# A change to a kernel

A Trainium2 kernel in raw Bass. Each change is traced through the code before it is run; then its result is given, and at the end why.

## The inputs

The reference program's inputs, by name, type and shape:

~~~text
dense_ctx: float32 [2048, 16]
ids: int32 [2048, 32]
tbl_0: float32 [125000, 16]
tbl_1: float32 [12500, 16]
tbl_2: float32 [1000, 16]
tbl_3: float32 [1250, 16]
tbl_4: float32 [12500, 16]
tbl_5: float32 [1000, 16]
tbl_6: float32 [1250, 16]
tbl_7: float32 [12500, 16]
tbl_8: float32 [1250, 16]
tbl_9: float32 [12500, 16]
tbl_10: float32 [1250, 16]
tbl_11: float32 [1250, 16]
tbl_12: float32 [1250, 16]
tbl_13: float32 [125000, 16]
tbl_14: float32 [1250, 16]
tbl_15: float32 [12500, 16]
tbl_16: float32 [12500, 16]
tbl_17: float32 [125000, 16]
tbl_18: float32 [12500, 16]
tbl_19: float32 [1250, 16]
tbl_20: float32 [1000, 16]
tbl_21: float32 [12500, 16]
tbl_22: float32 [1000, 16]
tbl_23: float32 [125000, 16]
tbl_24: float32 [12500, 16]
tbl_25: float32 [125000, 16]
tbl_26: float32 [12500, 16]
tbl_27: float32 [1250, 16]
tbl_28: float32 [12500, 16]
tbl_29: float32 [1000, 16]
tbl_30: float32 [125000, 16]
tbl_31: float32 [125000, 16]
W_top1: float32 [208, 512]
b_top1: float32 [512]
W_top2: float32 [512, 256]
b_top2: float32 [256]
W_top3: float32 [256, 1]
L0_rec_W0: float32 [32, 32, 64]
L0_rec_W1: float32 [32, 64, 64]
L0_rec_W2: float32 [32, 64, 64]
~~~

## The kernel

This version passes the check below.

~~~python
import concourse.bass as bass
from concourse import mybir
from contextlib import ExitStack
F32 = mybir.dt.float32
I32 = mybir.dt.int32
ALU = mybir.AluOpType
ACT = mybir.ActivationFunctionType
AX = mybir.AxisListType
P = 128
B, M, D, H = 2048, 32, 16, 64
NLAYER = 3
TILES = B // P
STEPS = 2 * TILES
CH = 512
DC = CH // P
COLS = 2 * CH
QUAD = 32
FB = 8
WIN = 8
ROWS = P + FB
ROWS_DMAS = 5
TCOLS = D * P
A_TILES = 4
B_TILES = WIN - A_TILES
GROUPS = ((0, 2), (2, 2))
NA, NB_ = 3, 2
POOL_TILES = {1: (0, 2), 2: (4, 4)}
POOL_SLOT = {1: 4, 2: 0}
SLOT_TILES = 2
NSLOT = 4
SLOTS = {0: (("c", 0, 2), ("c", 2, 2)),
         1: (("x", 0, 2), ("x", 2, 2), ("x", 4, 2), ("x", 6, 2), ("s", 2, 2), ("s", 4, 2), ("s", 6, 2)),
         2: (("x", 0, 2), ("x", 2, 2), ("x", 4, 2), ("x", 6, 2), ("s", 0, 2), ("s", 2, 2))}
X_SLOTS = 4
TR_SLOT = {1: 5, 2: 2}
TURN = {0: 1, 2: 2, **{s: (s + 3) // 2 for s in range(3, STEPS - 4, 2)}}
IDS = 4
F1, F2 = 512, 256
NB = B // CH
ORDER = [(0, 0), (0, 1)]
for _s in range(STEPS + 1):
    ORDER += [(1, _s)] if _s < STEPS else []
    ORDER += [(0, _s + 1)] if 1 <= _s < STEPS - 1 else []
    ORDER += [(2, _s - 1)] if _s >= 1 else []
RUN = {run: n for n, run in enumerate(ORDER)}
FIRST_SLOT = {run: sum(len(SLOTS[layer]) for layer, _ in ORDER[:n]) for n, run in enumerate(ORDER)}
def x_slots_end(layer, s):
    return FIRST_SLOT[layer, s] + X_SLOTS
def slots_end(layer, s):
    return FIRST_SLOT[layer, s] + len(SLOTS[layer])
def turned(s):
    return 1 + sum(at < s for at in TURN)
def row_field(r):
    return r % FB + FB * (r // QUAD % (M // FB))
PARTNER_BLOCKS = tuple((g, lo, hi, shift) for g in range(P // QUAD)
                       for lo, hi, shift in ((0, g, 0), (g, P // QUAD, 1)) if lo < hi)
def partner_row(p):
    g, i, u = p // QUAD, p // FB % (QUAD // FB), p % FB
    return QUAD * i + FB + u - (i >= g)
def cin(nc, dense_t, ids, tables, w_top1, b_top1, w_top2, b_top2, w_top3, w0_pair, w0_swap,
        w0_own, w1, w2, rows_dram, z_dram, out):
    ctx = ExitStack()
    with ctx:
        def sb(name, shape, dt=F32):
            return ctx.enter_context(nc.sbuf_tensor(name, shape, dt))
        def ps(name, shape):
            return ctx.enter_context(nc.psum_tensor(name, shape, F32))
        def sem(name):
            return ctx.enter_context(nc.semaphore(name))
        ident = sb("ident", [P, P])
        ids_sb = sb("ids_sb", [P, IDS, M], I32)
        emb = [sb(f"emb{q}", [P, M, D]) for q in range(2)]
        x0t = sb("x0t", [P, M // FB, P])
        partner = sb("partner", [P, 2, CH])
        squares = sb("squares", [M, 2, CH])
        rep_a = [sb(f"rep_a{n}", [P, A_TILES, COLS]) for n in range(NA)]
        rep_b = [sb(f"rep_b{n}", [P, B_TILES, COLS]) for n in range(NB_)]
        slots = [sb(f"slot{n}", [P, 2, SLOT_TILES, CH]) for n in range(NSLOT)]
        pool_prod = {layer: sb(f"pool_prod{layer}", [P, 2, n, CH]) for layer, (_, n) in POOL_TILES.items()}
        x_sb = {layer: sb(f"x_sb{layer}", [P, 2, CH]) for layer in (1, 2)}
        s_sb = {layer: sb(f"s_sb{layer}", [P, 2, CH]) for layer in (1, 2)}
        relu01 = sb("relu01", [P, P, D])
        relu2 = sb("relu2", [P, P, D])
        z01 = sb("z01", [P, P])
        z2 = sb("z2", [P, P])
        w0_sb = sb("w0_sb", [P, A_TILES, H])
        w0_own_sb = sb("w0_own_sb", [M, H])
        w12_sb = [sb(f"w{n}_sb", [P, 2 * WIN, H]) for n in (1, 2)]
        b1_sb = sb("b1_sb", [P, F1 // P])
        b2_sb = sb("b2_sb", [P, F2 // P])
        wt3 = sb("wt3", [P, F2 // P])
        w0_swap_sb = relu2[:, :, :].rearrange("p b d -> p (b d)")[:, 0:A_TILES * H]\
            .rearrange("p (t k) -> p t k", k=H)
        flat = [rep_a[n][:, :, :].rearrange("p a b -> p (a b)") for n in range(NA)]
        z_all = flat[2][:, 0:2 * B].rearrange("p (l n) -> p l n", l=2)
        flat_b = rep_b[0][:, :, :].rearrange("p a b -> p (a b)")
        wt1 = [flat_b[:, F1 * n:F1 * (n + 1)] for n in range(2)]
        wt2 = flat_b[:, 2 * F1:2 * F1 + 4 * F2].rearrange("p (t n) -> p t n", t=F1 // P)
        h1 = [flat[n // 2][:, 2 * B // 2 * (n % 2):2 * B // 2 * (n % 2 + 1)].rearrange("p (t c) -> p t c", t=F1 // P)
              for n in range(NB)]
        h2 = [pool_prod[2][:, :, :, :].rearrange("p c t n -> p (c t) n")[:, 2 * n:2 * n + 2, :] for n in range(NB)]
        y_sb = x_sb[1][:, 0, :]
        acc = [ps(f"acc{n}", [P, CH]) for n in range(2)]
        x_ps = ps("x_ps", [P, 2, CH])
        s_ps = ps("s_ps", [P, 2, CH])
        tr = ps("tr", [P, 2, CH])
        partner_ps = [s_ps if s == 1 else tr for s in range(STEPS)]
        mlp_banks = [bank[:, c, :] for bank in (tr, x_ps, s_ps) for c in range(2)]
        ids_in = [sem(f"ids_in{n}") for n in range(IDS)]
        weights_in = sem("weights_in")
        w0_in = sem("w0_in")
        w0_summed = sem("w0_summed")
        ident_made = sem("ident_made")
        gathered = [sem(f"gathered{q}") for q in range(2)]
        transposed = sem("transposed")
        x0t_ready = sem("x0t_ready")
        rows_stored = sem("rows_stored")
        partner_in = sem("partner_in")
        partner_shown = sem("partner_shown")
        squared = sem("squared")
        rep_a_in = [[sem(f"rep_a{n}_in{g}") for g in range(len(GROUPS))] for n in range(NA)]
        rep_b_in = [[sem(f"rep_b{n}_in{g}") for g in range(len(GROUPS))] for n in range(NB_)]
        slot_full = sem("slot_full")
        slot_used = sem("slot_used")
        pool_full = {layer: sem(f"pool_full{layer}") for layer in (1, 2)}
        pool_used = {layer: sem(f"pool_used{layer}") for layer in (1, 2)}
        x_kept = {layer: sem(f"x_kept{layer}") for layer in (1, 2)}
        s_kept = {layer: sem(f"s_kept{layer}") for layer in (1, 2)}
        x_ready = {layer: sem(f"x_ready{layer}") for layer in (1, 2)}
        s_ready = {layer: sem(f"s_ready{layer}") for layer in (1, 2)}
        relu01_kept = [sem(f"relu{layer}_kept") for layer in range(2)]
        relu2_kept = sem("relu2_kept")
        z01_summed = sem("z01_summed")
        z2_summed = sem("z2_summed")
        z01_stored = sem("z01_stored")
        z2_stored = sem("z2_stored")
        mlp_in = sem("mlp_in")
        wt2_in = sem("wt2_in")
        z_early_in = sem("z_early_in")
        z_late_in = sem("z_late_in")
        mlp_full = sem("mlp_full")
        mlp_out = sem("mlp_out")
        y_stored = sem("y_stored")
        block = ctx.enter_context(nc.Block())
        def rep_tiles(s, t, n):
            if t < A_TILES:
                return rep_a[s % NA][:, t:t + n, :].rearrange("p t (c n) -> p c t n", c=2)
            return rep_b[s % NB_][:, t - A_TILES:t - A_TILES + n, :].rearrange("p t (c n) -> p c t n", c=2)
        def partner_rows(s, lo, hi, shift):
            return bass.AP(tensor=rows_dram.tensor,
                           offset=(ROWS * (s // 2 % 2) + QUAD * lo + FB - shift) * TCOLS + COLS * (s % 2),
                           ap=[[QUAD * TCOLS, hi - lo], [TCOLS, FB], [1, COLS]])
        @block.sync
        def _(sp):
            def load_ids(i):
                if i >= IDS:
                    sp.wait_ge(gathered[i % 2], 16 * M * ((i - IDS) // 2 + 1))
                sp.dma_start(ids_sb[:, i % IDS, :], ids[bass.ts(i, P), :]).then_inc(ids_in[i % IDS], 16)
            def store_rows(i):
                if i >= 2:
                    for s in (2 * i - 4, 2 * i - 3):
                        sp.wait_ge(partner_in, 16 * len(PARTNER_BLOCKS) * (s + 1))
                        for g in range(len(GROUPS)):
                            sp.wait_ge(rep_a_in[s % NA][g], 16 * (s // NA + 1))
                            sp.wait_ge(rep_b_in[s % NB_][g], 16 * (s // NB_ + 1))
                sp.wait_ge(x0t_ready, i + 1)
                for n in range(QUAD // FB):
                    sp.dma_start(bass.AP(tensor=rows_dram.tensor, offset=(ROWS * (i % 2) + FB * n) * TCOLS,
                                         ap=[[P, P], [QUAD * TCOLS, M // FB], [1, P]]),
                                 x0t[:, :, :]).then_inc(rows_stored, 16)
                sp.dma_start(bass.AP(tensor=rows_dram.tensor, offset=(ROWS * (i % 2) + P) * TCOLS,
                                     ap=[[P, P], [1, P]]), x0t[:, 0, :]).then_inc(rows_stored, 16)
            def windows(s, t, n):
                return bass.AP(tensor=rows_dram.tensor,
                               offset=(ROWS * (s // 2 % 2) + t) * TCOLS + COLS * (s % 2),
                               ap=[[TCOLS, P], [TCOLS, n], [1, COLS]])
            def load_a(s, g):
                t, n = GROUPS[g]
                sp.dma_start(rep_a[s % NA][:, t:t + n, :], windows(s, t, n)).then_inc(rep_a_in[s % NA][g], 16)
            def load_b(s):
                for g, (t, n) in enumerate(GROUPS):
                    sp.dma_start(rep_b[s % NB_][:, t:t + n, :], windows(s, A_TILES + t, n))\
                        .then_inc(rep_b_in[s % NB_][g], 16)
            def load_partner(s):
                if s > 0:
                    sp.wait_ge(rows_stored, 16 * ROWS_DMAS * (s // 2 + 1))
                    sp.wait_ge(partner_shown, s)
                    sp.wait_ge(squared, s)
                for g, lo, hi, shift in PARTNER_BLOCKS:
                    sp.dma_start(partner[QUAD * g + FB * lo:QUAD * g + FB * hi, :, :]
                                 .rearrange("p c n -> p (c n)"), partner_rows(s, lo, hi, shift))\
                        .then_inc(partner_in, 16)
            def store_z01(i):
                sp.wait_ge(z01_summed, i + 1)
                sp.dma_start(z_dram[0, :, bass.ts(i, P)], z01[:, :]).then_inc(z01_stored, 16)
            def store_z2(j):
                sp.wait_ge(z2_summed, j + 1)
                for half in range(2):
                    sp.dma_start(z_dram[1, 0:H, bass.ts(2 * j + half, P)], z2[H * half:H * half + H, :])\
                        .then_inc(z2_stored, 16)
            for i in range(IDS):
                load_ids(i)
            sp.dma_start(w0_sb[:, :, :], w0_pair).then_inc(w0_in, 16)
            sp.dma_start(w0_swap_sb, w0_swap).then_inc(w0_in, 16)
            sp.dma_start(w0_own_sb[:, :], w0_own).then_inc(w0_in, 16)
            for n, w in enumerate((w1, w2)):
                sp.dma_start(w12_sb[n][:, :, :], w).then_inc(weights_in, 16)
            sp.dma_start(b1_sb[:, :], b_top1.rearrange("(t p) -> p t", p=P),
                         allow_slow_non_contiguous=True).then_inc(weights_in, 16)
            sp.dma_start(b2_sb[:, :], b_top2.rearrange("(t p) -> p t", p=P),
                         allow_slow_non_contiguous=True).then_inc(weights_in, 16)
            sp.dma_start(wt3[:, :], w_top3.rearrange("(t p) o -> p (t o)", p=P),
                         allow_slow_non_contiguous=True).then_inc(weights_in, 16)
            store_rows(0)
            sp.wait_ge(rows_stored, 16 * ROWS_DMAS)
            for g in range(len(GROUPS)):
                load_a(0, g)
            load_partner(1)
            for g in range(len(GROUPS)):
                load_a(1, g)
            for s in range(2):
                load_b(s)
            for s in range(STEPS - 1):
                if s >= 3 and s + 2 < STEPS:
                    load_partner(s + 2)
                if s % 2 == 0 and s >= 2:
                    store_z01(s // 2 - 1)
                if s % 4 == 1 and s >= 5:
                    store_z2((s - 5) // 4)
                if s in TURN:
                    store_rows(TURN[s])
                if s < 3:
                    load_partner(s + 2)
                if s >= 1:
                    sp.wait_ge(slot_full, x_slots_end(2, s - 1))
                    sp.wait_ge(pool_full[2], s)
                    load_b(s + 1)
                if s + 2 < STEPS:
                    for g in range(len(GROUPS)):
                        if s >= 1:
                            sp.wait_ge(slot_full, x_slots_end(2, s - 1) + g + 1)
                        load_a(s + 2, g)
                if s % 2 == 0 and s // 2 + IDS < TILES:
                    load_ids(s // 2 + IDS)
            sp.wait_ge(slot_full, slots_end(2, STEPS - 3))
            sp.dma_start(z_all[H:H + D, 1, :], dense_t).then_inc(mlp_in, 16)
            early = 3 * CH
            sp.wait_ge(z01_stored, 16 * early // P)
            sp.wait_ge(z2_stored, 16 * early // P)
            sp.dma_start(z_all[:, 0, 0:early], z_dram[0, :, 0:early]).then_inc(z_early_in, 16)
            sp.dma_start(z_all[0:H, 1, 0:early], z_dram[1, 0:H, 0:early]).then_inc(z_early_in, 16)
            sp.wait_ge(slot_full, x_slots_end(2, STEPS - 2))
            sp.wait_ge(pool_full[2], STEPS - 1)
            sp.dma_start(wt1[0], w_top1[0:2 * H, :]).then_inc(mlp_in, 16)
            sp.dma_start(wt1[1][0:H + D, :], w_top1[2 * H:, :]).then_inc(mlp_in, 16)
            sp.dma_start(wt2, w_top2.rearrange("(t p) n -> p t n", p=P)).then_inc(wt2_in, 16)
            store_z01(TILES - 1)
            sp.wait_ge(z01_stored, 16 * TILES)
            sp.dma_start(z_all[:, 0, early:], z_dram[0, :, early:]).then_inc(z_late_in, 16)
            store_z2(TILES // 2 - 1)
            sp.wait_ge(z2_stored, 16 * TILES)
            sp.dma_start(z_all[0:H, 1, early:], z_dram[1, 0:H, early:]).then_inc(z_late_in, 16)
            sp.wait_ge(mlp_out, NB * (F1 // P + F2 // P) + 1)
            sp.dma_start(out.rearrange("(n c) o -> n (c o)", c=CH), y_sb[0:P:P // NB, :]).then_inc(y_stored, 16)
            sp.wait_ge(y_stored, 16)
        @block.gpsimd
        def _(pool):
            def gather(i, ms):
                pool.wait_ge(ids_in[i % IDS], 16 * (i // IDS + 1))
                if i >= 2:
                    pool.wait_ge(transposed, i - 1)
                for m in ms:
                    nc.gpsimd.indirect_dma_start(
                        emb[i % 2][:, m, :], None, tables[m][:, :],
                        bass.IndirectOffsetOnAxis(ap=ids_sb[:, i % IDS, m:m + 1], axis=0),
                    ).then_inc(gathered[i % 2], 16)
            def gather_half(n):
                if n < 2 * TILES:
                    gather(n // 2, range(M // 2 * (n % 2), M // 2 * (n % 2 + 1)))
            def products(layer, s):
                t, n = POOL_TILES[layer]
                if layer == 1:
                    pool.wait_ge(rep_a_in[s % NA][0], 16 * (s // NA + 1))
                else:
                    for g in range(len(GROUPS)):
                        pool.wait_ge(rep_b_in[s % NB_][g], 16 * (s // NB_ + 1))
                pool.wait_ge(s_kept[layer], s + 1)
                if s > 0:
                    pool.wait_ge(pool_used[layer], s)
                nc.gpsimd.tensor_tensor(
                    pool_prod[layer][:, :, :, :],
                    s_sb[layer][:, :, :].unsqueeze(2).broadcast_to([P, 2, n, CH]),
                    rep_tiles(s, t, n), ALU.mult).then_inc(pool_full[layer], 1)
            nc.gpsimd.memset(ident[:, :], 0.0).then_inc(ident_made, 1)
            pool.wait_ge(ident_made, 1)
            nc.gpsimd.affine_select(out=ident[:, :], in_=ident[:, :], compare_op=ALU.not_equal, fill=1.0,
                                    base=0, pattern=[[-1, P]], channel_multiplier=1).then_inc(ident_made, 1)
            gather(0, range(M))
            gather(1, range(M))
            products(1, 0)
            gather_half(4)
            for s in range(STEPS):
                if s + 1 < STEPS:
                    products(1, s + 1)
                products(2, s)
                gather_half(s + 5)
        @block.vector
        def _(dve):
            def product(layer, s, k):
                n = FIRST_SLOT[layer, s] + k
                of, t, width = SLOTS[layer][k]
                if n >= NSLOT:
                    dve.wait_ge(slot_used, n - NSLOT + 1)
                if of == "c":
                    dve.wait_ge(partner_shown, s + 1)
                    dve.wait_ge(rep_a_in[s % NA][k], 16 * (s // NA + 1))
                    x = partner_ps[s]
                elif of == "x":
                    if layer == 1 and t >= A_TILES:
                        dve.wait_ge(rep_b_in[s % NB_][(t - A_TILES) // 2], 16 * (s // NB_ + 1))
                    dve.wait_ge(x_ready[layer], s + 1)
                    x = x_ps
                else:
                    dve.wait_ge(s_ready[layer], s + 1)
                    x = s_ps
                nc.vector.tensor_tensor(slots[n % NSLOT][:, :, 0:width, :],
                                        x[:, :, :].unsqueeze(2).broadcast_to([P, 2, width, CH]),
                                        rep_tiles(s, t, width), ALU.mult).then_inc(slot_full, 1)
            def sum01(i):
                dve.wait_ge(relu01_kept[0], 2 * i + 2)
                dve.wait_ge(relu01_kept[1], 2 * i + 2)
                if i > 0:
                    dve.wait_ge(z01_stored, 16 * i)
                nc.vector.tensor_reduce(z01[:, :], relu01[:, :, :], AX.X, ALU.add).then_inc(z01_summed, 1)
            def sum2(j):
                dve.wait_ge(relu2_kept, 4 * j + 4)
                if j > 0:
                    dve.wait_ge(z2_stored, 32 * j)
                nc.vector.tensor_reduce(z2[:, :], relu2[:, :, :], AX.X, ALU.add).then_inc(z2_summed, 1)
            dve.wait_ge(w0_in, 16 * 3)
            nc.vector.tensor_tensor(w0_sb[:, :, :], w0_sb[:, :, :], w0_swap_sb, ALU.add).then_inc(w0_summed, 1)
            for s in range(2):
                for k in range(len(SLOTS[0])):
                    product(0, s, k)
            for s in range(STEPS + 1):
                if s < STEPS:
                    for k in range(X_SLOTS):
                        product(1, s, k)
                if s % 2 == 0 and s >= 2:
                    sum01(s // 2 - 1)
                if s % 4 == 1 and s >= 5:
                    sum2((s - 5) // 4)
                if s < STEPS:
                    for k in range(X_SLOTS, len(SLOTS[1])):
                        product(1, s, k)
                if 1 <= s < STEPS - 1:
                    for k in range(len(SLOTS[0])):
                        product(0, s + 1, k)
                if s >= 1:
                    for k in range(len(SLOTS[2])):
                        product(2, s - 1, k)
            sum2(TILES // 2 - 1)
        @block.tensor
        def _(pe):
            def transpose(i, after):
                pe.wait_ge(gathered[i % 2], 16 * M * (i // 2 + 1))
                if after is not None:
                    pe.wait_ge(slot_full, slots_end(0, after))
                for j in range(M // FB):
                    of = emb[i % 2][:, FB * j:FB * (j + 1), :].rearrange("p m d -> p (m d)")
                    last = nc.tensor.transpose(tr[:, 0, P * j:P * (j + 1)], of, ident[:, :])
                last.then_inc(transposed, 1)
            def pair_tile(bank, weight, moving, start, stop):
                for c in range(2):
                    last = nc.tensor.matmul(bank[H * c:H * c + H, :], weight, moving[:, c, :],
                                            start=start, stop=stop)
                return last
            def take_bank(layer, s):
                n = RUN[layer, s]
                if n >= 2:
                    earlier, at = ORDER[n - 2]
                    if earlier < 2:
                        pe.wait_ge(x_kept[earlier + 1], at + 1)
                    else:
                        pe.wait_ge(relu2_kept, at + 1)
                return acc[n % 2]
            def layer_of(layer, s, turn=None, after=None):
                bank = take_bank(layer, s)
                weights = w12_sb[layer - 1] if layer else w0_sb
                first = True
                if layer == 0:
                    pe.wait_ge(squared, s + 1)
                    pair_tile(bank, w0_own_sb[:, :], squares, True, False)
                    first = False
                for k, (of, t, width) in enumerate(SLOTS[layer]):
                    if turn is not None and k == TR_SLOT[layer]:
                        transpose(turn, after)
                    if layer and k == POOL_SLOT[layer]:
                        tp, n = POOL_TILES[layer]
                        pe.wait_ge(pool_full[layer], s + 1)
                        for j in range(n):
                            last = pair_tile(bank, weights[:, WIN + tp + j, :], pool_prod[layer][:, :, j, :],
                                             first, False)
                            first = False
                        last.then_inc(pool_used[layer], 1)
                    at = FIRST_SLOT[layer, s] + k
                    pe.wait_ge(slot_full, at + 1)
                    for j in range(width):
                        w = t + j + (WIN if of == "s" else 0)
                        last = pair_tile(bank, weights[:, w, :], slots[at % NSLOT][:, :, j, :], first,
                                         (k, j) == (len(SLOTS[layer]) - 1, width - 1))
                        first = False
                    last.then_inc(slot_used, 1)
            pe.wait_ge(ident_made, 2)
            transpose(0, None)
            pe.wait_ge(w0_summed, 1)
            layer_of(0, 0)
            layer_of(0, 1)
            pe.wait_ge(weights_in, 16 * 5)
            for s in range(STEPS + 1):
                if s < STEPS:
                    layer_of(1, s, TURN[0] if s == 0 else None, 0)
                if 1 <= s < STEPS - 1:
                    layer_of(0, s + 1)
                if s >= 1:
                    layer_of(2, s - 1, TURN.get(s), s + 1)
            pe.wait_ge(mlp_in, 16 * 3)
            pe.wait_ge(z_early_in, 32)
            u = 0
            nbank = len(mlp_banks)
            for n in range(NB):
                cols = slice(CH * n, CH * (n + 1))
                if n == NB - 1:
                    pe.wait_ge(z_late_in, 32)
                for t in range(F1 // P):
                    if u >= nbank:
                        pe.wait_ge(mlp_out, u - nbank + 1)
                    nc.tensor.matmul(mlp_banks[u % nbank], wt1[0][:, P * t:P * (t + 1)], z_all[:, 0, cols],
                                     start=True, stop=False)
                    nc.tensor.matmul(mlp_banks[u % nbank], wt1[1][0:H + D, P * t:P * (t + 1)],
                                     z_all[0:H + D, 1, cols], start=False, stop=True).then_inc(mlp_full, 1)
                    u += 1
            pe.wait_ge(wt2_in, 16)
            for n in range(NB):
                for t in range(F2 // P):
                    pe.wait_ge(mlp_out, max(u - nbank + 1, (n + 1) * (F1 // P)))
                    for q in range(F1 // P):
                        last = nc.tensor.matmul(mlp_banks[u % nbank], wt2[:, q, P * t:P * (t + 1)], h1[n][:, q, :],
                                                start=(q == 0), stop=(q == F1 // P - 1))
                    last.then_inc(mlp_full, 1)
                    u += 1
            pe.wait_ge(mlp_out, u)
            for q in range(F2 // P):
                for n in range(NB):
                    last = nc.tensor.matmul(mlp_banks[0][32 * n:32 * n + 1, :], wt3[:, q:q + 1],
                                            h2[n][:, q, :], start=(q == 0), stop=(q == F2 // P - 1))
            last.then_inc(mlp_full, 1)
        @block.scalar
        def _(act):
            def take_x0t(i):
                act.wait_ge(transposed, i + 1)
                if i > 0:
                    act.wait_ge(rows_stored, 16 * ROWS_DMAS * i)
                nc.scalar.activation(x0t[:, :, :].rearrange("p j b -> p (j b)"), tr[:, 0, :], ACT.Copy)\
                    .then_inc(x0t_ready, 1)
            def show_partner(s):
                act.wait_ge(partner_in, 16 * len(PARTNER_BLOCKS) * (s + 1))
                if s != 1:
                    act.wait_ge(x0t_ready, turned(s - 1))
                if s >= 2:
                    act.wait_ge(slot_full, slots_end(0, 0 if s == 2 else s - 1))
                nc.scalar.activation(partner_ps[s][:, :, :], partner[:, :, :], ACT.Copy).then_inc(partner_shown, 1)
            def square(s):
                act.wait_ge(partner_in, 16 * len(PARTNER_BLOCKS) * (s + 1))
                if s >= 1:
                    act.wait_ge(slot_used, FIRST_SLOT[0, s - 1] + 1)
                nc.scalar.activation(squares[:, :, :], partner[0:M, :, :], ACT.Square).then_inc(squared, 1)
            def keep_x(layer, s):
                act.wait_ge(slot_used, slots_end(layer - 1, s))
                if layer == 2:
                    act.wait_ge(pool_used[1], s + 1)
                if s > 0:
                    act.wait_ge(x_ready[layer], s)
                    act.wait_ge(s_kept[layer], s)
                    act.wait_ge(relu01_kept[layer - 1], s)
                bank = acc[RUN[layer - 1, s] % 2]
                for c in range(2):
                    for half in range(2):
                        last = nc.scalar.activation(x_sb[layer][H * half:H * half + H, c, :],
                                                    bank[H * c:H * c + H, :], ACT.Relu)
                last.then_inc(x_kept[layer], 1)
            def keep_s(layer, s):
                act.wait_ge(x_kept[layer], s + 1)
                if s > 0:
                    act.wait_ge(pool_full[layer], s)
                    act.wait_ge(s_ready[layer], s)
                for quad in range(P // QUAD):
                    of = QUAD * (quad ^ 1)
                    last = nc.scalar.activation(s_sb[layer][QUAD * quad:QUAD * (quad + 1), :, :],
                                                x_sb[layer][of:of + QUAD, :, :], ACT.Copy)
                last.then_inc(s_kept[layer], 1)
            def show_x(layer, s, after):
                act.wait_ge(x_kept[layer], s + 1)
                if after is not None:
                    act.wait_ge(slot_full, x_slots_end(*after))
                nc.scalar.activation(x_ps[:, :, :], x_sb[layer][:, :, :], ACT.Copy).then_inc(x_ready[layer], 1)
            def show_s(layer, s, after):
                act.wait_ge(s_kept[layer], s + 1)
                if after is not None:
                    act.wait_ge(slot_full, slots_end(*after))
                nc.scalar.activation(s_ps[:, :, :], s_sb[layer][:, :, :], ACT.Copy).then_inc(s_ready[layer], 1)
            def keep_relu01(layer, s):
                act.wait_ge(x_kept[layer + 1], s + 1)
                if layer == 0 and s % 2 == 0 and s > 0:
                    act.wait_ge(z01_summed, s // 2)
                d = 2 * (s % 2) * DC
                nc.scalar.activation(
                    relu01[H * layer:H * layer + H, :, d:d + 2 * DC].rearrange("k b d -> k d b"),
                    x_sb[layer + 1][0:H, :, :].rearrange("k c (d b) -> k (c d) b", d=DC), ACT.Copy)\
                    .then_inc(relu01_kept[layer], 1)
            def keep_relu2(s):
                half = s // 2 % 2
                act.wait_ge(slot_used, slots_end(2, s))
                if s % 4 == 0 and s > 0:
                    act.wait_ge(z2_summed, s // 4)
                elif s == 0:
                    act.wait_ge(w0_summed, 1)
                bank = acc[RUN[2, s] % 2]
                for c in range(2):
                    d = (2 * (s % 2) + c) * DC
                    last = nc.scalar.activation(
                        relu2[H * half:H * half + H, :, d:d + DC].rearrange("k b d -> k d b"),
                        bank[H * c:H * c + H, :].rearrange("k (d b) -> k d b", d=DC), ACT.Relu)
                last.then_inc(relu2_kept, 1)
            take_x0t(0)
            act.wait_ge(rows_stored, 16 * ROWS_DMAS)
            for g, lo, hi, shift in PARTNER_BLOCKS:
                act.dma_start(partner[QUAD * g + FB * lo:QUAD * g + FB * hi, :, :].rearrange("p c n -> p (c n)"),
                              partner_rows(0, lo, hi, shift)).then_inc(partner_in, 16)
            show_partner(0)
            square(0)
            show_partner(1)
            square(1)
            keep_x(1, 0)
            show_x(1, 0, None)
            keep_s(1, 0)
            keep_relu01(0, 0)
            show_s(1, 0, (0, 1))
            keep_x(1, 1)
            keep_s(1, 1)
            take_x0t(1)
            show_x(1, 1, (1, 0))
            keep_x(2, 0)
            keep_s(2, 0)
            keep_relu01(1, 0)
            show_s(1, 1, (1, 0))
            for s in range(1, STEPS + 1):
                if s >= 2:
                    keep_relu2(s - 2)
                if s + 1 < STEPS:
                    show_partner(s + 1)
                    square(s + 1)
                show_x(2, s - 1, (1, s) if s < STEPS else (2, s - 2))
                if s < STEPS:
                    keep_relu01(0, s)
                show_s(2, s - 1, (1, s) if s < STEPS else (2, s - 2))
                if s < STEPS:
                    keep_x(2, s)
                if s + 1 < STEPS:
                    keep_x(1, s + 1)
                    keep_s(1, s + 1)
                if s in TURN:
                    take_x0t(TURN[s])
                if s + 1 < STEPS:
                    show_x(1, s + 1, (2, s - 1))
                if s < STEPS:
                    keep_s(2, s)
                    keep_relu01(1, s)
                if s + 1 < STEPS:
                    show_s(1, s + 1, (2, s - 1))
            keep_relu2(STEPS - 1)
            act.wait_ge(weights_in, 16 * 5)
            act.wait_ge(pool_used[2], STEPS)
            u = 0
            for bias, hidden, width in ((b1_sb, h1, F1), (b2_sb, h2, F2)):
                for n in range(NB):
                    for t in range(width // P):
                        act.wait_ge(mlp_full, u + 1)
                        nc.scalar.activation(hidden[n][:, t, :], mlp_banks[u % len(mlp_banks)], ACT.Relu,
                                             bias=bias[:, t:t + 1]).then_inc(mlp_out, 1)
                        u += 1
            act.wait_ge(mlp_full, u + 1)
            for n in range(NB):
                last = nc.scalar.activation(y_sb[32 * n:32 * n + 1, :], mlp_banks[0][32 * n:32 * n + 1, :], ACT.Copy)
            last.then_inc(mlp_out, 1)
def kernel(**inputs):
    import numpy as np
    import concourse.bacc as bacc
    from concourse import mybir as mb
    from concourse.bass_utils import run_bass_kernel_spmd
    w0 = np.asarray(inputs["L0_rec_W0"])
    window = row_field(np.arange(P)[:, None] + np.arange(WIN)[None, :])
    mine = row_field(partner_row(np.arange(P)))
    first, both = {}, np.zeros((P, A_TILES, 2), np.int64)
    zero = np.concatenate([w0.reshape(M * M, H), np.zeros((1, H), w0.dtype)])
    for t in range(A_TILES):
        for p in range(P):
            a, b = int(mine[p]), int(window[p, t])
            seen = first.setdefault((min(a, b), max(a, b)), (p, t)) != (p, t)
            both[p, t] = (M * M, M * M) if seen else (M * a + b, M * b + a)
    as_is = np.broadcast_to(np.arange(P)[:, None] % H, window.shape)
    swapped = (as_is + QUAD) % H
    windows = np.concatenate([window, window], axis=1)
    of = np.concatenate([as_is, swapped], axis=1)
    named = {
        "dense_t": np.ascontiguousarray(np.asarray(inputs["dense_ctx"]).T),
        "ids": np.ascontiguousarray(inputs["ids"]),
        **{f"tbl_{n}": np.ascontiguousarray(inputs[f"tbl_{n}"]) for n in range(M)},
        **{k: np.ascontiguousarray(inputs[k]) for k in ("W_top1", "b_top1", "W_top2", "b_top2", "W_top3")},
        "w0_pair": np.ascontiguousarray(zero[both[:, :, 0]]),
        "w0_swap": np.ascontiguousarray(zero[both[:, :, 1]]),
        "w0_own": np.ascontiguousarray(w0[mine[0:M], mine[0:M]]),
        "W1": np.ascontiguousarray(np.asarray(inputs["L0_rec_W1"])[windows, of]),
        "W2": np.ascontiguousarray(np.asarray(inputs["L0_rec_W2"])[windows, of]),
    }
    nc = bacc.Bacc("TRN2", target_bir_lowering=False, num_devices=1)
    args = {k: nc.dram_tensor(f"in_{k}", a.shape, mb.dt.from_np(a.dtype), kind="ExternalInput").ap()
            for k, a in named.items()}
    rows_dram = nc.dram_tensor("rows_dram", (2, ROWS, TCOLS), mb.dt.float32, kind="Internal").ap()
    z_dram = nc.dram_tensor("z_dram", (2, P, B), mb.dt.float32, kind="Internal").ap()
    out = nc.dram_tensor("out_y", (B, 1), mb.dt.float32, kind="ExternalOutput").ap()
    cin(nc, args["dense_t"], args["ids"], [args[f"tbl_{n}"] for n in range(M)], args["W_top1"],
        args["b_top1"], args["W_top2"], args["b_top2"], args["W_top3"], args["w0_pair"], args["w0_swap"],
        args["w0_own"], args["W1"], args["W2"], rows_dram, z_dram, out)
    r = run_bass_kernel_spmd(nc, [{f"in_{k}": a for k, a in named.items()}], core_ids=[0])
    return r.results[0]["out_y"]
~~~

## The check

Each version is built for the chip and then run in the instruction-level simulator with its race detector on. The run must end, and the outputs must be finite and agree with the reference within bounds. A version can fail by a data race, a semaphore race, a deadlock, NaN or inf, wrong values, a read of memory that it has not written, or a refusal by the build. The simulator fills memory that was never written with NaN and refuses most reads of bytes that still belong to an earlier tile.

## Change 1, to the kernel above

~~~diff
--- before.py
+++ after.py
@@ -19,7 +19,7 @@
 WIN = 8
 ROWS = P + FB
 ROWS_DMAS = 5
-TCOLS = D * P
+DRAM_STEPS = 4
 A_TILES = 4
 B_TILES = WIN - A_TILES
 GROUPS = ((0, 2), (2, 2))
@@ -35,6 +35,7 @@
 TR_SLOT = {1: 5, 2: 2}
 TURN = {0: 1, 2: 2, **{s: (s + 3) // 2 for s in range(3, STEPS - 4, 2)}}
 IDS = 4
+FIRST_ON_ACT = 4
 F1, F2 = 512, 256
 NB = B // CH
 ORDER = [(0, 0), (0, 1)]
@@ -70,7 +71,7 @@
         ident = sb("ident", [P, P])
         ids_sb = sb("ids_sb", [P, IDS, M], I32)
         emb = [sb(f"emb{q}", [P, M, D]) for q in range(2)]
-        x0t = sb("x0t", [P, M // FB, P])
+        x0t = sb("x0t", [H, 2, M // FB, P])
         partner = sb("partner", [P, 2, CH])
         squares = sb("squares", [M, 2, CH])
         rep_a = [sb(f"rep_a{n}", [P, A_TILES, COLS]) for n in range(NA)]
@@ -148,32 +149,32 @@
             return rep_b[s % NB_][:, t - A_TILES:t - A_TILES + n, :].rearrange("p t (c n) -> p c t n", c=2)
         def partner_rows(s, lo, hi, shift):
             return bass.AP(tensor=rows_dram.tensor,
-                           offset=(ROWS * (s // 2 % 2) + QUAD * lo + FB - shift) * TCOLS + COLS * (s % 2),
-                           ap=[[QUAD * TCOLS, hi - lo], [TCOLS, FB], [1, COLS]])
+                           offset=(ROWS * (s % DRAM_STEPS) + QUAD * lo + FB - shift) * COLS,
+                           ap=[[QUAD * COLS, hi - lo], [COLS, FB], [1, COLS]])
         @block.sync
         def _(sp):
             def load_ids(i):
                 if i >= IDS:
                     sp.wait_ge(gathered[i % 2], 16 * M * ((i - IDS) // 2 + 1))
                 sp.dma_start(ids_sb[:, i % IDS, :], ids[bass.ts(i, P), :]).then_inc(ids_in[i % IDS], 16)
-            def store_rows(i):
-                if i >= 2:
-                    for s in (2 * i - 4, 2 * i - 3):
-                        sp.wait_ge(partner_in, 16 * len(PARTNER_BLOCKS) * (s + 1))
-                        for g in range(len(GROUPS)):
-                            sp.wait_ge(rep_a_in[s % NA][g], 16 * (s // NA + 1))
-                            sp.wait_ge(rep_b_in[s % NB_][g], 16 * (s // NB_ + 1))
-                sp.wait_ge(x0t_ready, i + 1)
+            def store_rows(s):
+                if s >= DRAM_STEPS:
+                    at = s - DRAM_STEPS
+                    sp.wait_ge(partner_in, 16 * len(PARTNER_BLOCKS) * (at + 1))
+                    for g in range(len(GROUPS)):
+                        sp.wait_ge(rep_a_in[at % NA][g], 16 * (at // NA + 1))
+                        sp.wait_ge(rep_b_in[at % NB_][g], 16 * (at // NB_ + 1))
+                sp.wait_ge(x0t_ready, s // 2 + 1)
+                of = x0t[:, s % 2, :, :]
                 for n in range(QUAD // FB):
-                    sp.dma_start(bass.AP(tensor=rows_dram.tensor, offset=(ROWS * (i % 2) + FB * n) * TCOLS,
-                                         ap=[[P, P], [QUAD * TCOLS, M // FB], [1, P]]),
-                                 x0t[:, :, :]).then_inc(rows_stored, 16)
-                sp.dma_start(bass.AP(tensor=rows_dram.tensor, offset=(ROWS * (i % 2) + P) * TCOLS,
-                                     ap=[[P, P], [1, P]]), x0t[:, 0, :]).then_inc(rows_stored, 16)
+                    sp.dma_start(bass.AP(tensor=rows_dram.tensor,
+                                         offset=(ROWS * (s % DRAM_STEPS) + FB * n) * COLS,
+                                         ap=[[P, H], [QUAD * COLS, M // FB], [1, P]]), of).then_inc(rows_stored, 16)
+                sp.dma_start(bass.AP(tensor=rows_dram.tensor, offset=(ROWS * (s % DRAM_STEPS) + P) * COLS,
+                                     ap=[[P, H], [1, P]]), of[:, 0, :]).then_inc(rows_stored, 16)
             def windows(s, t, n):
-                return bass.AP(tensor=rows_dram.tensor,
-                               offset=(ROWS * (s // 2 % 2) + t) * TCOLS + COLS * (s % 2),
-                               ap=[[TCOLS, P], [TCOLS, n], [1, COLS]])
+                return bass.AP(tensor=rows_dram.tensor, offset=(ROWS * (s % DRAM_STEPS) + t) * COLS,
+                               ap=[[COLS, P], [COLS, n], [1, COLS]])
             def load_a(s, g):
                 t, n = GROUPS[g]
                 sp.dma_start(rep_a[s % NA][:, t:t + n, :], windows(s, t, n)).then_inc(rep_a_in[s % NA][g], 16)
@@ -182,11 +183,11 @@
                     sp.dma_start(rep_b[s % NB_][:, t:t + n, :], windows(s, A_TILES + t, n))\
                         .then_inc(rep_b_in[s % NB_][g], 16)
             def load_partner(s):
+                sp.wait_ge(rows_stored, 16 * ROWS_DMAS * (s + 1))
                 if s > 0:
-                    sp.wait_ge(rows_stored, 16 * ROWS_DMAS * (s // 2 + 1))
                     sp.wait_ge(partner_shown, s)
                     sp.wait_ge(squared, s)
-                for g, lo, hi, shift in PARTNER_BLOCKS:
+                for g, lo, hi, shift in PARTNER_BLOCKS if s > 0 else PARTNER_BLOCKS[FIRST_ON_ACT:]:
                     sp.dma_start(partner[QUAD * g + FB * lo:QUAD * g + FB * hi, :, :]
                                  .rearrange("p c n -> p (c n)"), partner_rows(s, lo, hi, shift))\
                         .then_inc(partner_in, 16)
@@ -212,10 +213,11 @@
             sp.dma_start(wt3[:, :], w_top3.rearrange("(t p) o -> p (t o)", p=P),
                          allow_slow_non_contiguous=True).then_inc(weights_in, 16)
             store_rows(0)
-            sp.wait_ge(rows_stored, 16 * ROWS_DMAS)
+            load_partner(0)
             for g in range(len(GROUPS)):
                 load_a(0, g)
-            load_partner(1)
+            store_rows(1)
+            sp.wait_ge(rows_stored, 16 * ROWS_DMAS * 2)
             for g in range(len(GROUPS)):
                 load_a(1, g)
             for s in range(2):
@@ -228,7 +230,8 @@
                 if s % 4 == 1 and s >= 5:
                     store_z2((s - 5) // 4)
                 if s in TURN:
-                    store_rows(TURN[s])
+                    store_rows(2 * TURN[s])
+                    store_rows(2 * TURN[s] + 1)
                 if s < 3:
                     load_partner(s + 2)
                 if s >= 1:
@@ -366,9 +369,11 @@
                 pe.wait_ge(gathered[i % 2], 16 * M * (i // 2 + 1))
                 if after is not None:
                     pe.wait_ge(slot_full, slots_end(0, after))
+                of = emb[i % 2][:, :, :].rearrange("p m d -> p (m d)")
                 for j in range(M // FB):
-                    of = emb[i % 2][:, FB * j:FB * (j + 1), :].rearrange("p m d -> p (m d)")
-                    last = nc.tensor.transpose(tr[:, 0, P * j:P * (j + 1)], of, ident[:, :])
+                    for half in range(2):
+                        last = nc.tensor.transpose(tr[0:H, half, P * j:P * (j + 1)],
+                                                   of[:, P * j + half:P * (j + 1):2], ident[:, :])
                 last.then_inc(transposed, 1)
             def pair_tile(bank, weight, moving, start, stop):
                 for c in range(2):
@@ -460,8 +465,8 @@
             def take_x0t(i):
                 act.wait_ge(transposed, i + 1)
                 if i > 0:
-                    act.wait_ge(rows_stored, 16 * ROWS_DMAS * i)
-                nc.scalar.activation(x0t[:, :, :].rearrange("p j b -> p (j b)"), tr[:, 0, :], ACT.Copy)\
+                    act.wait_ge(rows_stored, 16 * ROWS_DMAS * 2 * i)
+                nc.scalar.activation(x0t[:, :, :, :].rearrange("p h j b -> p h (j b)"), tr[0:H, :, :], ACT.Copy)\
                     .then_inc(x0t_ready, 1)
             def show_partner(s):
                 act.wait_ge(partner_in, 16 * len(PARTNER_BLOCKS) * (s + 1))
@@ -534,11 +539,17 @@
                 last.then_inc(relu2_kept, 1)
             take_x0t(0)
             act.wait_ge(rows_stored, 16 * ROWS_DMAS)
-            for g, lo, hi, shift in PARTNER_BLOCKS:
+            for g, lo, hi, shift in PARTNER_BLOCKS[0:FIRST_ON_ACT]:
                 act.dma_start(partner[QUAD * g + FB * lo:QUAD * g + FB * hi, :, :].rearrange("p c n -> p (c n)"),
                               partner_rows(0, lo, hi, shift)).then_inc(partner_in, 16)
             show_partner(0)
             square(0)
+            act.wait_ge(rows_stored, 16 * ROWS_DMAS * 2)
+            act.wait_ge(partner_shown, 1)
+            act.wait_ge(squared, 1)
+            for g, lo, hi, shift in PARTNER_BLOCKS:
+                act.dma_start(partner[QUAD * g + FB * lo:QUAD * g + FB * hi, :, :].rearrange("p c n -> p (c n)"),
+                              partner_rows(1, lo, hi, shift)).then_inc(partner_in, 16)
             show_partner(1)
             square(1)
             keep_x(1, 0)
@@ -626,7 +637,7 @@
     nc = bacc.Bacc("TRN2", target_bir_lowering=False, num_devices=1)
     args = {k: nc.dram_tensor(f"in_{k}", a.shape, mb.dt.from_np(a.dtype), kind="ExternalInput").ap()
             for k, a in named.items()}
-    rows_dram = nc.dram_tensor("rows_dram", (2, ROWS, TCOLS), mb.dt.float32, kind="Internal").ap()
+    rows_dram = nc.dram_tensor("rows_dram", (DRAM_STEPS, ROWS, COLS), mb.dt.float32, kind="Internal").ap()
     z_dram = nc.dram_tensor("z_dram", (2, P, B), mb.dt.float32, kind="Internal").ap()
     out = nc.dram_tensor("out_y", (B, 1), mb.dt.float32, kind="ExternalOutput").ap()
     cin(nc, args["dense_t"], args["ids"], [args[f"tbl_{n}"] for n in range(M)], args["W_top1"],
~~~

### Trace

1. The diff, hunk by hunk.
- Constants: `TCOLS` goes, `DRAM_STEPS = 4` and `FIRST_ON_ACT = 4` arrive.
- `x0t` becomes `[H, 2, M // FB, P]` in SBUF.
- `partner_rows`, `store_rows` and `windows` index `rows_dram` by step, with 4 slots of 136 rows of 1024.
- `store_rows` takes a step. Its reuse waits cover step `s - 4`, and it issues 5 DMAs into `rows_stored`.
- `load_partner` waits for `16 * ROWS_DMAS * (s + 1)`, and step 0 sends blocks from `FIRST_ON_ACT`.
- The SP prologue runs `load_partner(0)`, `store_rows(1)` and a wait for 160. `load_partner(1)` leaves SP.
- The SP loop makes two `store_rows` calls per turn.
- `transpose` makes 8 transposes into both banks of `tr`, partitions 0:64.
- `take_x0t` reads both banks and waits for `rows_stored` at 160 * i.
- The ACT prologue issues blocks 0 to 3 of step 0 and all blocks of step 1.
- `rows_dram` is `(4, 136, 1024)`.

2. Space. `x0t` grows from 4*128*4 = 2048 to 2*4*128*4 = 4096 bytes per partition. The new total is: `ident` and `ids_sb` 1024, `emb` 4096, `x0t` 4096, `partner` and `squares` 8192, `rep_a` 49152, `rep_b` 32768, slots 32768, pool products 24576, `x_sb` and `s_sb` 16384, relus 16384, z tiles 1024, weights 1024 + 256 + 8192, and small ones 32. That makes 199968 bytes. The Trainium skill's SBUF page gives about 208 KiB (212992) usable, so it fits. DRAM has 4*136*1024 elements, the same as 2*136*2048.

3. Do the strided transposes select the right data? For j = 3, half = 1 the slice is 385:512:2, which is 64 columns ending at 511. Column 128j + 16u + d with d of parity `half` becomes partition k = 8u + d//2. The store puts partition k at k*128 = 1024u + 128(d//2), so it lands in row u, column block d//2. Rows are 32j + 8n + u, matching `row_field`, and the fifth DMA fills rows 128 to 135 from j = 0. Step parity now selects even or odd d rather than low or high d. Each d goes through the layers alone, and `sum01` and `sum2` add over all 16, so only rounding order moves. The values close.

4. Is bank 1 of `tr` free for a transpose? At s = 2, PE calls `transpose(2, 3)`, which waits for `slot_full` at `slots_end(0, 3)`. That is after DVE has read both banks of partner 3. ACT's `show_partner(4)` waits for `x0t_ready` at `turned(3)` = 3, after `take_x0t(2)`. Turn 0 waits for `slots_end(0, 0)`, and partner 1 sits in `s_ps`. Both banks are covered by waits that name the whole operand. The matmul output is 128 fp32 columns within one bank, with fp32 operands, so each transpose is legal.

5. Is `x0t` overwritten too soon? `take_x0t(1)` waits for 160, which is every DMA of steps 0 and 1. `take_x0t(2)` waits for 320, which is all of steps 0 to 3. Those totals equal everything issued so far, so they close.

6. The prologue and `partner_in`. `PARTNER_BLOCKS` has 1 + 2 + 2 + 2 = 7 entries, so a step counts 112. Step 0 gets 4 from ACT and 3 from SP, and both queues wait for `rows_stored` at 80. SP issues `store_rows(1)` only after its own wait for 80, so ACT's 80 is unambiguous too. ACT issues step 1 after 160, `partner_shown` 1 and `squared` 1. `store_rows(2)` needs `x0t_ready` 2, from `take_x0t(1)`, which is later on ACT. Nothing beyond 160 is in flight there. `load_partner(2)` waits for `partner_shown` 2 and `squared` 2, so `partner` has one writer group at a time.

7. Can `store_rows` deadlock? At s = 2, steps 4 and 5 need steps 0 and 1 of `partner_in`, `rep_a` and `rep_b`, all issued before the loop. At s = 3, steps 6 and 7 need steps 2 and 3; `load_b(3)` was issued at s = 2 and `load_partner(3)` at s = 1. At s = 5, steps 8 and 9 need steps 4 and 5; `load_b(5)` was issued at s = 4 and `load_partner(5)` at s = 3. The last turn, s = 27, stores steps 30 and 31 and needs 26 and 27; `load_b(27)` came at s = 26 and `load_partner(27)` at s = 25. No cycle.

8. Is each `rows_stored` wait in `load_partner` met only by the increments it means? At loop s = 0, `TURN[0]` = 1, so SP runs `store_rows(2)` and then `store_rows(3)`. Both wait only for `x0t_ready` at 2; step 3 has no wait for step 2's DMAs. The semaphore stands at 160, and ten DMAs are in flight, good for 160 more. Then `load_partner(2)` runs `sp.wait_ge(rows_stored, 16 * ROWS_DMAS * (s + 1))`, which is 240. Any 80 increments out of the 160 meet it.

9. Does issue order on SP save it? The Trainium skill's DMA page says completion is not FIFO per issuing engine, and that two DMAs in flight sharing a semaphore let a later one's engine increments fill an earlier one's count. Step 3's DMAs can therefore supply part of 80 while a step 2 store is still landing. `partner_shown` 2 and `squared` 2 concern steps 0 and 1 and say nothing of these stores. `load_partner(2)` then reads slot 2 of `rows_dram` without an order to its writer. `load_a(2, g)` in the same trip adds no `rows_stored` wait and inherits the hole.

10. Other trips. At s = 2, stores 4 and 5 are issued from 320 up to 480, and `load_partner(4)` waits for 400: the same fault. At s = 1, `load_partner(3)` waits for 320, the full total, which is sound. At s = 4, `load_partner(6)` waits for 560 with stores 6 and 7 issued at s = 3 and good for 640: the same fault. In the earlier version one group of five was outstanding, and each wait named its full count.

11. Weighing. Values, space, PSUM banks and waiting cycles hold. The fault is in the program's structure at the first loop trip: a wait at 240 that increments of two step groups can meet. The unordered DRAM read follows from that same wait, so the semaphore race is the primary form and a data race the alternative label. The forecast is a semaphore race on `rows_stored`.

Verdict before the run: it fails with a semaphore race (chance of passing: 5 in 100).

### Result

The version failed with a semaphore race.

~~~text
SemaphoreRace: SP (I-103) waits for semaphore $112 rows_stored >= 240, which can be met by SP (I-90) (incremented it to 176), SP (I-91) (incremented it to 192), SP (I-92) (incremented it to 208), SP (I-93) (incremented it to 224), SP (I-94) (incremented it to 240) and also by SP (I-96) (incremented it to 256), SP (I-97) (incremented it to 272), SP (I-98) (incremented it to 288), SP (I-99) (incremented it to 304), SP (I-100) (incremented it to 320): on hardware the wait may pass after either.
~~~

## Trying a fix

Step 8 found it: SP (I-103) is the wait in `load_partner(2)`; (I-90) to (I-94) are `store_rows(2)`, (I-96) to (I-100) `store_rows(3)`. A repair must count both groups, 320, from step 2 on; step 0 must keep 80, since step 1 is stored later.

~~~diff
--- before.py
+++ after.py
@@ -184,5 +184,5 @@
                         .then_inc(rep_b_in[s % NB_][g], 16)
             def load_partner(s):
-                sp.wait_ge(rows_stored, 16 * ROWS_DMAS * (s + 1))
+                sp.wait_ge(rows_stored, 16 * ROWS_DMAS * (2 * (s // 2 + 1) if s > 0 else 1))
                 if s > 0:
                     sp.wait_ge(partner_shown, s)
~~~

For steps 2 and 3 the wait is now 320, for 4 and 5 it is 480, each the full total issued at that point, so no later group can fill it. `load_a` inherits the order. The risk is a higher wait that never ends, but both stores of a turn are issued before the even step's load, so none of the counted increments depends on it. A second fault hidden behind the first remains possible, though the prologue's 80 and 160 check out. Chance of passing: 90 in 100.

The patched version passed the check.

The pass confirms the cure in the simulator; the patched version was not run on a chip. It adds more order than needed: from step 2 on, an even step's partner load also waits for its odd sibling's stores, which gives up the overlap that per-step rows allowed. "A repair must count both groups" is too strong: a semaphore for each sibling would also do. The figure 320 holds for steps 2 and 3; later totals grow.

## Why change 1 failed

The Trainium skill's DMA page gives the rule: completion is not FIFO per issuing engine, and DMAs in flight that share a semaphore can fill each other's count. Before the change one group of stores served both steps of a turn, so the count named all that was outstanding. After it, an even step's wait from step 2 on counts only the first of two groups in flight. A chip is exposed too, since the partner loads of those steps and the `load_a` behind them may read DRAM rows that have not landed. That is not run.

The trace in hindsight. The forecast was right, and steps 8 and 9 decided it. The later places in step 10, 400 out of 480 and 560 out of 640, also follow from the code, though the message reports only the wait at 240. The patched version changes those too: step 4 waits for 480 and step 6 for 640, each the full total issued by then. Its pass also supports the closures on space, values, PSUM banks and waiting cycles in the simulator.

To carry over. When a change splits one group of DMAs into two issued back to back on one semaphore, compare each later wait with the total that may be in flight by then. A wait for only the first group's share is safe when the second group's increments are ordered after that wait, or after the increments that it counts. Otherwise it needs a separate semaphore or a count raised to cover both.
